# A change to a kernel

A Trainium2 kernel in Tile. Each change is traced through the code before it is run; then its result is given, and at the end why.

## The inputs

From the reference program:

~~~python
kernel_name = 'mk_adj_resnorm_d2_adj_256_fabafa'
def setup_inputs(seed: int = 0):
    np.random.seed(seed)
    _w = jnp.asarray
    def _rec_inputs():
        import jax
        import jax.numpy as jnp
        _gk = jax.random.key(seed)
        x = -0.0002928 + 1 * jax.random.normal(jax.random.fold_in(_gk, 1), (16, 1024, 256), jnp.float32)
        _a = jax.random.bernoulli(jax.random.fold_in(_gk, 2), 0.03125, (1024, 1024))
        _a = jnp.logical_or(_a, jnp.swapaxes(_a, -1, -2))
        _a = jnp.logical_or(_a, jnp.eye(1024, dtype=bool))
        _af = _a.astype(jnp.float32)
        _af = _af * jax.random.uniform(jax.random.fold_in(_gk, 3), (1024, 1024), jnp.float32, 0.05, 5.06092)
        adj = _af
        return x, adj
    x, adj = _rec_inputs()
    def _L0_gnn_setup():
        import jax, jax.numpy as jnp
        import numpy as np
        HEADS = 4
        key = jax.random.key(seed)
        k1, k2, k3 = jax.random.split(key, 3)
        B, N, C = (16, 1024, 256)
        x = jax.random.normal(k1, (B, N, C), dtype=jnp.float32)
        para = jnp.ones((1, C, 32, 32), dtype=jnp.float32)
        adj = jax.random.normal(k2, (N, N), dtype=jnp.float32)
        kv_w = jax.random.normal(k3, (C, 2 * C), dtype=jnp.float32) * 0.02
        return {'x': x, 'para': para, 'adj': adj, 'kv_w': kv_w}
    _L0_gnn_all = _L0_gnn_setup()
    _L0_gnn_in = {k: v for k, v in _L0_gnn_all.items() if k in ('para', 'kv_w', )}
    del _L0_gnn_all
    def _L1_gnn_setup():
        import jax, jax.numpy as jnp
        import numpy as np
        EPS = 1e-05
        def _batchnorm(x, gamma, beta):
            mu = jnp.mean(x, axis=0)
            var = jnp.var(x, axis=0)
            return (x - mu) * jax.lax.rsqrt(var + EPS) * gamma + beta
        key = jax.random.key(seed)
        ks = jax.random.split(key, 4)
        b, n, d, h, o = (32, 2048, 256, 512, 256)
        features = jax.random.normal(ks[0], (b, n, d), dtype=jnp.float32)
        A = jax.random.uniform(ks[1], (n, n), dtype=jnp.float32)
        lim1 = float(np.sqrt(6.0 / (d + h)))
        W1 = jax.random.uniform(ks[2], (h, d), minval=-lim1, maxval=lim1, dtype=jnp.float32)
        b1 = jnp.zeros((h,), jnp.float32)
        lim2 = float(np.sqrt(6.0 / (h + o)))
        W2 = jax.random.uniform(ks[3], (o, h), minval=-lim2, maxval=lim2, dtype=jnp.float32)
        b2 = jnp.zeros((o,), jnp.float32)
        g1 = jnp.ones((h,), jnp.float32)
        be1 = jnp.zeros((h,), jnp.float32)
        g2 = jnp.ones((o,), jnp.float32)
        be2 = jnp.zeros((o,), jnp.float32)
        return {'features': features, 'A': A, 'W1': W1, 'b1': b1, 'g1': g1, 'be1': be1, 'W2': W2, 'b2': b2, 'g2': g2, 'be2': be2}
    _L1_gnn_all = _L1_gnn_setup()
    _L1_gnn_in = {k: v for k, v in _L1_gnn_all.items() if k in ('W1', 'b1', 'g1', 'be1', 'W2', 'b2', 'g2', 'be2', )}
    del _L1_gnn_all
    return {
        "x": x,
        "adj": adj,
        "L0_gnn_para": _L0_gnn_in["para"],
        "L0_gnn_kv_w": _L0_gnn_in["kv_w"],
        "L1_gnn_W1": _L1_gnn_in["W1"],
        "L1_gnn_b1": _L1_gnn_in["b1"],
        "L1_gnn_g1": _L1_gnn_in["g1"],
        "L1_gnn_be1": _L1_gnn_in["be1"],
        "L1_gnn_W2": _L1_gnn_in["W2"],
        "L1_gnn_b2": _L1_gnn_in["b2"],
        "L1_gnn_g2": _L1_gnn_in["g2"],
        "L1_gnn_be2": _L1_gnn_in["be2"],
    }
~~~

## The kernel

This version passes the check below. Parts that the changes do not touch are left out, as marked.

~~~python
from contextlib import ExitStack
import numpy as np
import concourse.bass as bass
import concourse.tile as tile
from concourse import mybir
from concourse.masks import make_identity
from concourse._compat import with_exitstack
F32 = mybir.dt.float32
I32 = mybir.dt.int32
AF = mybir.ActivationFunctionType
ALU = mybir.AluOpType
AX = mybir.AxisListType
PSUM = bass.MemoryType.PSUM
DRAM = bass.MemoryType.DRAM
P = 128
HALF = 512
EPS = 1e-5
# ... lines 18 to 35 left out
):
    nc = tc.nc
    B, N, C = x.shape
    H = 4
    D = C // H
    NCH = N // P
    CC = C // P
    FH = W1.shape[0]
    HC = FH // P
    scale = float((1.0 + 1e-06) / (np.sqrt(D) + 1e-06))
    const = ctx.enter_context(tc.tile_pool(name="g_const", bufs=1))
    small = ctx.enter_context(tc.tile_pool(name="g_small", bufs=4))
    dram = ctx.enter_context(tc.tile_pool(name="g_scratch", bufs=1, space=DRAM))
    ps_s = ctx.enter_context(tc.tile_pool(name="g_ps_s", bufs=2, space=PSUM))
    ps_t = ctx.enter_context(tc.tile_pool(name="g_ps_t", bufs=2, space=PSUM))
    ps_o = ctx.enter_context(tc.tile_pool(name="g_ps_o", bufs=2, space=PSUM))
    def tile_s(name):
        return ps_s.tile([P, N], F32, tag="s", name=name)
    def tile_t(name):
        return ps_t.tile([P, HALF], F32, tag="t", name=name)
    def tile_o(name):
        return ps_o.tile([P, D], F32, tag="o", name=name)
    x1_d = [dram.tile([P, NCH, C], F32, tag=f"x1_{b}", name=f"x1_{b}") for b in range(B)]
# ... lines 59 to 67 left out
    def rsqrt(dst, src, eps):
        n = dst.shape[1]
        if eps:
            nc.gpsimd.tensor_scalar(dst, src, eps, None, ALU.add)
            src = dst
        nc.gpsimd.tensor_tensor(dst, src, mhalf[:, :n], ALU.pow)
    def layernorm(t, name):
        st = small.tile([P, NCH, 6], F32, tag="ln_st", name=f"st_{name}")
        mv = small.tile([P, NCH, 2], F32, tag="ln_mv", name=f"mv_{name}")
        rstd = small.tile([P, NCH], F32, tag="ln_rs", name=f"rs_{name}")
        for n in range(NCH):
            nc.vector.bn_stats(st[:, n, :], t[:, n, :])
            nc.vector.bn_aggr(mv[:, n, :], st[:, n, :])
        rsqrt(rstd, mv[:, :, 1], EPS)
        for n in range(NCH):
            nc.vector.tensor_scalar(
                t[:, n, :], t[:, n, :], mv[:, n, 0:1], rstd[:, n : n + 1], ALU.subtract, ALU.mult
            )
# ... lines 86 to 98 left out
    with (
        tc.tile_pool(name="g_l0c", bufs=1) as l0c,
        tc.tile_pool(name="g_xp", bufs=3) as xp,
        tc.tile_pool(name="g_xTp", bufs=2) as xTp,
        tc.tile_pool(name="g_crp", bufs=1) as crp,
        tc.tile_pool(name="g_wgp", bufs=NCH) as wgp,
        tc.tile_pool(name="g_qkv", bufs=2) as qkv,
        tc.tile_pool(name="g_pp", bufs=3) as pp,
        tc.tile_pool(name="g_ptp", bufs=3) as ptp,
    ):
        para_s = l0c.tile([P, CC, N], F32, name="para_s")
        kvw_s = l0c.tile([P, CC, 2 * C], F32, name="kvw_s")
        st = {}
# ... lines 112 to 120 left out
        def prologue(b):
            s = st[b]
            xt = s["x"]
            steps = []
            def step(f, *a):
                steps.append((f, a))
            def begin():
                s["xT"] = xTp.tile([P, CC, N], F32, tag="xT", name=f"xT_{b}")
                csum = small.tile([P, NCH], F32, tag="csum", name=f"csum_{b}")
                nc.vector.tensor_reduce(csum, xt, AX.X, ALU.add)
                s["ncol"] = small.tile([P, NCH], F32, tag="ncol", name=f"ncol_{b}")
                nc.vector.tensor_scalar(s["ncol"], csum, -1.0 / C, None, ALU.mult)
# ... lines 133 to 138 left out
                nc.vector.tensor_copy(s["xT"][:, c, half * HALF : (half + 1) * HALF], pt)
# ... lines 140 to 150 left out
                w = wgp.tile([P, N], F32, tag="wg", name=f"wg_{b}_{n}")
# ... lines 152 to 157 left out
            def graph_mm(c, part):
                if part == 0:
                    s["pg"] = tile_s(f"pg_{b}_{c}")
                    if c == 0:
                        s["qT"] = qkv.tile([P, CC, N], F32, tag="qT", name=f"qT_{b}")
                ps = s["pg"]
                for n in range(4 * part, 4 * part + 4):
                    for half in range(2):
                        hs = slice(half * HALF, (half + 1) * HALF)
                        nc.tensor.matmul(
                            ps[:, hs], xt[:, n, c * P : (c + 1) * P], s["wg", n][:, hs],
                            start=(n == 0), stop=(n == NCH - 1),
                        )
                if part == 1:
                    q = s["qT"][:, c, :]
                    nc.vector.scalar_tensor_tensor(
                        q, ps, -scale, para_s[:, c, :], op0=ALU.mult, op1=ALU.mult
                    )
                    nc.scalar.activation(q, q, AF.Relu)
# ... lines 177 to 254 left out
        def outputs(i):
# ... lines 256 to 265 left out
            if h == H - 1 and n == NCH - 1:
                layernorm(s["x"], f"l0_{b}")
                nc.gpsimd.dma_start(x1_d[b], s["x"])
                del st[b]
# ... lines 270 to 274 left out
        for i in range(len(units)):
# ... lines 276 to 284 left out
            if pending:
                f, a = pending.pop(0)
# ... lines 287 to 293 left out
    def transpose_weights(src, dst, rows, colsn, pool):
        t = pool.tile([P, rows // P, colsn], F32, name=f"wl_{rows}")
        nc.sync.dma_start(t, src.rearrange("(r p) c -> p r c", p=P))
        for c in range(colsn // P):
            pt = tile_t(f"pw_{rows}_{c}")
# ... lines 299 to 303 left out
    with (
        tc.tile_pool(name="g_wl", bufs=1) as wl,
        tc.tile_pool(name="g_ah", bufs=1) as ah,
        tc.tile_pool(name="g_x1p", bufs=3) as x1p,
        tc.tile_pool(name="g_aggp", bufs=2) as aggp,
        tc.tile_pool(name="g_hp", bufs=2) as hp,
    ):
# ... lines 311 to 318 left out
        for n in range(NCH):
            blk = adj_s[:, n, n * P : (n + 1) * P]
            nc.vector.tensor_add(blk, blk, ident)
            nc.vector.scalar_tensor_tensor(
                scr, blk, 1.0, ident, op0=ALU.mult, op1=ALU.mult, accum_out=diag[:, n : n + 1]
# ... lines 324 to 334 left out
        rsqrt(dinv, deg, 0.0)
        for n in range(NCH):
            nc.vector.tensor_scalar(adj_s[:, n, :], adj_s[:, n, :], dinv[:, n : n + 1], None, ALU.mult)
        for m in range(NCH):
            for half in range(2):
                pt = tile_t(f"pah_{m}_{half}")
# ... lines 341 to 344 left out
                nc.vector.tensor_scalar(
                    ahT[:, m, half * HALF : (half + 1) * HALF], pt, dinv[:, m : m + 1], None, ALU.mult
                )
        agg = {}
        def aggregate(b):
            xt = x1p.tile([P, NCH, C], F32, tag="x1", name=f"x1l_{b}")
            nc.sync.dma_start(xt, x1_d[b])
            t = aggp.tile([P, CC, N], F32, tag="agg", name=f"agg_{b}")
            for c in range(CC):
                ps = tile_s(f"pagg_{b}_{c}")
                for m in range(NCH):
                    for half in range(2):
                        hs = slice(half * HALF, (half + 1) * HALF)
                        nc.tensor.matmul(
                            ps[:, hs], xt[:, m, c * P : (c + 1) * P], ahT[:, m, hs],
# ... lines 360 to 363 left out
        def linear1(b):
            t = agg.pop(b)
            ht = hp.tile([P, HC, N], F32, tag="h", name=f"hw_{b}")
            for k in range(HC):
                ps = tile_s(f"ph_{b}_{k}")
                for c in range(CC):
                    for half in range(2):
                        hs = slice(half * HALF, (half + 1) * HALF)
# ... lines 372 to 375 left out
                nc.scalar.activation(ht[:, k, :], ps, AF.Identity, bias=cols["b1"][:, k : k + 1])
                for half in range(2):
                    nc.vector.bn_stats(
                        bn1_st[:, k, 2 * b + half, :], ht[:, k, half * HALF : (half + 1) * HALF]
# ... lines 380 to 387 left out
    def batchnorm_coeffs(stats, gamma, k, name):
        mv = const.tile([P, k, 2], F32, name=f"{name}_mv")
        sg = const.tile([P, k], F32, name=f"{name}_sg")
        for j in range(k):
            nc.vector.bn_aggr(mv[:, j, :], stats[:, j].rearrange("p a s -> p (a s)"))
        rsqrt(sg, mv[:, :, 1], EPS)
        nc.vector.tensor_mul(sg, sg, gamma)
        return mv, sg
    with tc.tile_pool(name="g_o2p", bufs=1) as o2p:
# ... lines 397 to 399 left out
        with tc.tile_pool(name="g_hl", bufs=3) as hl:
            mv1, sg1 = batchnorm_coeffs(bn1_st, cols["g1"], HC, "bn1")
            for b in range(B):
                ht = hl.tile([P, HC, N], F32, tag="hl", name=f"hl_{b}")
                nc.sync.dma_start(ht, h_d[b])
                for k in range(HC):
                    nc.vector.tensor_scalar(
                        ht[:, k, :], ht[:, k, :], mv1[:, k, 0:1], sg1[:, k : k + 1],
                        ALU.subtract, ALU.mult,
                    )
                    nc.scalar.activation(
                        ht[:, k, :], ht[:, k, :], AF.Relu, bias=cols["be1"][:, k : k + 1]
                    )
                for c in range(CC):
                    ps = tile_s(f"po2_{b}_{c}")
                    for k in range(HC):
                        for half in range(2):
                            hs = slice(half * HALF, (half + 1) * HALF)
# ... lines 418 to 421 left out
                    nc.scalar.activation(
                        o2T[b][:, c, :], ps, AF.Identity, bias=cols["b2"][:, c : c + 1]
                    )
                    for half in range(2):
                        nc.vector.bn_stats(
                            bn2_st[:, c, 2 * b + half, :],
                            o2T[b][:, c, half * HALF : (half + 1) * HALF],
                        )
        with tc.tile_pool(name="g_fin", bufs=4) as fin:
            mv2, sg2 = batchnorm_coeffs(bn2_st, cols["g2"], CC, "bn2")
            for b in range(B):
                xt = fin.tile([P, NCH, C], F32, tag="xf", name=f"xf_{b}")
                nc.sync.dma_start(xt, x1_d[b])
                for c in range(CC):
                    o = o2T[b][:, c, :]
                    nc.vector.tensor_scalar(
                        o, o, mv2[:, c, 0:1], sg2[:, c : c + 1], ALU.subtract, ALU.mult
                    )
                    nc.scalar.activation(o, o, AF.Identity, bias=cols["be2"][:, c : c + 1])
                for pair in range(NCH // 2):
                    pt = tile_t(f"pf_{b}_{pair}")
                    for j in range(2):
                        n = 2 * pair + j
# ... lines 445 to 449 left out
                    xs = xt[:, 2 * pair : 2 * pair + 2, :].rearrange("p n c -> p (n c)")
                    nc.vector.tensor_add(xs, pt, xs)
                layernorm(xt, f"l1_{b}")
                nc.gpsimd.dma_start(out[b].rearrange("(n p) c -> p n c", p=P), xt)
# ... lines 454 to 471 left out
):
    nc = tc.nc
    B, N, C = x.shape
    H = 4
    D = C // H
    NCH = N // P
    CC = C // P
    FH = W1.shape[0]
    HC = FH // P
    scale = float((1.0 + 1e-06) / (np.sqrt(D) + 1e-06))
    const = ctx.enter_context(tc.tile_pool(name="const", bufs=1))
    small = ctx.enter_context(tc.tile_pool(name="small", bufs=4))
    dram = ctx.enter_context(tc.tile_pool(name="scratch", bufs=1, space=DRAM))
# ... lines 485 to 491 left out
    def tile_s(name):
        return psum["s"].tile([P, N], F32, tag="s", name=name)
    def tile_t(name):
        return psum["t"].tile([P, HALF], F32, tag="t", name=name)
    def tile_o(name):
        return psum["o"].tile([P, HALF], F32, tag="o", name=name)
    x1_d = [dram.tile([P, NCH, C], F32, tag=f"x1_{b}", name=f"x1_{b}") for b in range(B)]
    c_d = [dram.tile([1, N], F32, tag=f"c_{b}", name=f"c_{b}") for b in range(B)]
    dinv_d = dram.tile([1, N], F32, tag="dinv", name="dinv")
    den_d = [dram.tile([H, HALF], F32, tag=f"den_{g}", name=f"den_{g}") for g in range(2 * B)]
# ... lines 502 to 510 left out
    def rsqrt(dst, src, eps):
        n = dst.shape[1]
        if eps:
            nc.gpsimd.tensor_scalar(dst, src, eps, None, ALU.add)
            src = dst
        nc.gpsimd.tensor_tensor(dst, src, mhalf[:, :n], ALU.pow)
    def layernorm(t, name):
        st = small.tile([P, NCH, 6], F32, tag="ln_st", name=f"st_{name}")
        mv = small.tile([P, NCH, 2], F32, tag="ln_mv", name=f"mv_{name}")
        rstd = small.tile([P, NCH], F32, tag="ln_rs", name=f"rs_{name}")
        for n in range(NCH):
            nc.vector.bn_stats(st[:, n, :], t[:, n, :])
            nc.vector.bn_aggr(mv[:, n, :], st[:, n, :])
        rsqrt(rstd, mv[:, :, 1], EPS)
        for n in range(NCH):
# ... lines 526 to 531 stand in the diff
            if b is None:
                nc.vector.tensor_add(dst, ps, src)
            else:
                nc.vector.scalar_tensor_tensor(dst, ps, b, src, op0=ALU.add, op1=ALU.add)
        up, low = bias or (None, None)
        def p1():
            t["a"] = bank(f"a_{name}")
            mm(1, t["a"], True)
            t["p1"] = temps("p1", name)
            nc.scalar.copy(t["p1"], t["a"])
# ... lines 542 to 546 left out
        def p2():
            mm(2, t["a"], False)
            if up is None:
                nc.scalar.copy(out[0], t["a"])
            else:
                nc.scalar.activation(out[0], t["a"], AF.Identity, bias=up)
# ... lines 553 to 577 left out
    H0, H1 = slice(0, HALF), slice(HALF, N)
    C0, C1 = slice(0, P), slice(P, C)
    M0, M1 = slice(0, NCH // 2), slice(NCH // 2, NCH)
# ... lines 581 to 589 left out
    xp = ctx.enter_context(tc.tile_pool(name="xp", bufs=3))
    graph = ExitStack()
    crp = graph.enter_context(tc.tile_pool(name="crp", bufs=1))
    wgp = graph.enter_context(tc.tile_pool(name="wgp", bufs=NCH))
    adjp = graph.enter_context(tc.tile_pool(name="adjp", bufs=1))
    xTp = graph.enter_context(tc.tile_pool(name="xTp", bufs=1))
    r_all = const.tile([P, B * H, 4, 2], F32, name="r_all")
    with (
        tc.tile_pool(name="l0c", bufs=1) as l0c,
        tc.tile_pool(name="qkv", bufs=2) as qkv,
        tc.tile_pool(name="pp", bufs=4) as pp,
        tc.tile_pool(name="accp", bufs=2) as accp,
        tc.tile_pool(name="rdp", bufs=1) as rdp,
        tc.tile_pool(name="op", bufs=3) as op,
    ):
        adj_s = adjp.tile([P, NCH, N], F32, tag="adj", name="adj_s")
        para_s = pap.tile([P, CC, N], F32, tag="pa", name="para_s")
        kvw_s = l0c.tile([P, CC, 2 * C], F32, name="kvw_s")
        st = {}
        def load_x(b):
            t = xp.tile([P, NCH, C], F32, tag="x", name=f"x_{b}")
            src = x[b].rearrange("(n p) c -> p n c", p=P)
            if b == 0:
                for n in range(0, NCH, 4):
                    nc.sync.dma_start(t[:, n : n + 4, :], src[:, n : n + 4, :])
            else:
                nc.sync.dma_start(t, src)
            st[b] = {"x": t}
# ... lines 618 to 626 left out
        def prologue(b):
            s = st[b]
            xt = s["x"]
            first, steps, side = [], [], []
            def step(f, *a):
                steps.append((f, a))
            def begin():
                csum = small.tile([P, NCH], F32, tag="csum", name=f"csum_{b}")
                nc.vector.tensor_reduce(csum, xt, AX.X, ALU.add)
                s["ccol"] = small.tile([P, NCH], F32, tag="ccol", name=f"ccol_{b}")
                nc.vector.tensor_scalar(s["ccol"], csum, 1.0 / C, None, ALU.mult)
                if b == 0:
                    return
                ncol = small.tile([P, NCH], F32, tag="ncol", name=f"ncol_{b}")
                nc.vector.tensor_scalar(ncol, csum, -1.0 / C, None, ALU.mult)
                nc.sync.dma_start(c_d[b].rearrange("o (n p) -> p (o n)", p=P), ncol)
# ... lines 643 to 650 stand in the diff
                for j in range(4):
# ... lines 652 to 658 stand in the diff
                    hs = slice(half * HALF, (half + 1) * HALF)
                    for c in range(CC):
                        nc.tensor.matmul(
                            s["crow"][:, hs], ncmat, s["xT"][:, c, hs],
                            start=(c == 0), stop=(c == CC - 1),
                        )
            def weights_abs(n):
                w = wgp.tile([P, N], F32, tag="wg", name=f"wg_{b}_{n}")
                nc.scalar.activation(w, s["crow"], AF.Abs, bias=s["ccol"][:, n : n + 1])
                s["wg", n] = w
            def weights_tanh(n):
                w = s["wg", n]
                nc.scalar.activation(w, w, AF.Tanh, scale=0.5)
            def weights_adj(n):
                w = s["wg", n]
# ... lines 674 to 693 stand in the diff
                    q, ps, -scale, para_s[:, c, hs], op0=ALU.mult, op1=ALU.mult
                )
                nc.scalar.activation(q, q, AF.Relu)
            def graph_first(n):
                if n == 0:
                    both = tile_s("pg_0_0")
                    s["pg"] = [both[:, H0], both[:, H1], tile_o("pg_0_1_0"), tile_o("pg_0_1_1")]
                    s["qT"] = qkv.tile([P, CC, N], F32, tag="qT", name="qT_0")
                for c in range(CC):
                    for half, hs in enumerate((H0, H1)):
                        nc.tensor.matmul(
                            s["pg"][2 * c + half], xt[:, n, c * P : (c + 1) * P], s["wg", n][:, hs],
                            start=(n == 0), stop=(n == NCH - 1),
                        )
                if n == NCH - 1:
                    for c in range(CC):
                        for half, hs in enumerate((H0, H1)):
                            queries(c, hs, s["pg"][2 * c + half])
            def keys(kc, half):
                if kc == 0 and half == 0:
                    s["kT"] = qkv.tile([P, CC, N], F32, tag="kT", name=f"kT_{b}")
                ps = tile_t(f"pk_{b}_{kc}_{half}")
                hs = slice(half * HALF, (half + 1) * HALF)
                for c in range(CC):
                    nc.tensor.matmul(
                        ps, kvw_s[:, c, kc * P : (kc + 1) * P], s["xT"][:, c, hs],
                        start=(c == 0), stop=(c == CC - 1),
                    )
                nc.scalar.copy(s["kT"][:, kc, hs], ps)
            def values(pair):
                if pair == 0:
                    s["v"] = qkv.tile([P, NCH, C], F32, tag="v", name=f"v_{b}")
                pt = tile_t(f"pv_{b}_{pair}")
                for j in range(2):
                    n = 2 * pair + j
                    for c in range(CC):
                        nc.tensor.matmul(
# ... lines 731 to 751 stand in the diff
                side.append((weights_abs, (n,)))
                side.append((weights_tanh, (n,)))
                if n:
                    side.append((weights_adj, (n - 1,)))
            side.append((weights_adj, (NCH - 1,)))
            return first, steps, side
        PAIRS = H // 2
        units = [
            (b, pr, qh, m) for b in range(B) for pr in range(PAIRS) for qh in range(2)
# ... lines 761 to 765 left out
        def scores(i):
            b, pr, qh, m = units[i]
            qT, kT = st[b]["qT"], st[b]["kT"]
            ps = tile_s(f"ps_{i}")
            for kh in range(2):
                for hd in range(2):
                    r = slice(hd * D, (hd + 1) * D)
                    ks = slice(m * P + kh * D, m * P + (kh + 1) * D)
                    nc.tensor.matmul(
                        ps[kh * D : (kh + 1) * D, hd * HALF : (hd + 1) * HALF], kT[r, pr, ks],
                        qT[r, pr, qh * HALF : (qh + 1) * HALF], start=True, stop=True,
# ... lines 777 to 780 left out
        def outputs(i):
            b, pr, qh, m = units[i]
            s, p = st[b], A.pop(i)
            if m == 0:
                G[b, pr, qh] = {
                    "po": [tile_o(f"po_{i}_{kh}") for kh in range(2)],
                    "acc": accp.tile([P, N], F32, tag="acc", name=f"acc_{i}"),
                }
            g = G[b, pr, qh]
            for hd in range(2):
                h = 2 * pr + hd
                for kh in range(2):
                    r = slice(kh * D, (kh + 1) * D)
                    nc.tensor.matmul(
                        g["po"][kh][hd * D : (hd + 1) * D, :], s["v"][r, m, h * D : (h + 1) * D],
                        p[r, hd * HALF : (hd + 1) * HALF], start=(m == 0), stop=(m == NCH - 1),
# ... lines 797 to 799 left out
            elif m == 1:
                nc.vector.tensor_add(g["acc"], g.pop("p0"), p)
            else:
                nc.vector.tensor_add(g["acc"], g["acc"], p)
            if m == NCH - 1:
                k = (b * PAIRS + pr) * 2 + qh
                g["oT"] = op.tile([P, HALF], F32, tag="oT", name=f"oT_{k}")
                nc.scalar.copy(g["oT"], g["po"][0])
                nc.vector.tensor_add(g["oT"], g["po"][1], g["oT"])
        def normalise(b, pr):
            k = b * PAIRS + pr
            den = tile_t(f"den_{k}")
            for i in range(4):
                nc.tensor.matmul(
                    den[i * 32 : (i + 1) * 32, :], ones[:, :32],
                    G[b, pr, i // 2]["acc"][:, (i % 2) * HALF : (i % 2 + 1) * HALF],
                    start=True, stop=True,
                )
            row = rdp.tile([P, HALF], F32, tag="drow", name=f"drow_{k}")
            nc.scalar.copy(row, den)
            for i in range(4):
                nc.sync.dma_start(den_d[k][i : i + 1, :], row[i * 32 : i * 32 + 1, :])
            for qh in range(2):
                col = small.tile([P, 4, 2], F32, tag="dcol", name=f"dcol_{k}_{qh}")
# ... lines 824 to 828 left out
                G[b, pr, qh]["col"] = col
        def residual(b, pr, qh):
            g, s = G.pop((b, pr, qh)), st[b]
            k = (b * PAIRS + pr) * 2 + qh
            nc.vector.reciprocal(r_all[:, k], g["col"])
            pt = tile_t(f"poT_{k}")
            for j in range(4):
                nc.tensor.transpose(
                    pt[:, j * P : (j + 1) * P], g["oT"][:, j * P : (j + 1) * P], ident
                )
            o = rdp.tile([P, 4, 2, D], F32, tag="o", name=f"o_{k}")
            nc.vector.tensor_mul(
                o, pt.rearrange("p (n h d) -> p n h d", h=2, d=D),
                r_all[:, k].unsqueeze(3).to_broadcast([P, 4, 2, D]),
# ... lines 843 to 852 stand in the diff
            del fs[:k]
        aht = {}
        wl = {}
        dg = const.tile([P, 7, NCH], F32, name="dg")
        rows, diag, colh, deg, dinv = dg[:, 0], dg[:, 1], dg[:, 2:4], dg[:, 4], dg[:, 5]
        scr = const.tile([P, P], F32, name="scr")
        def load_weights():
            t = xTp.tile([P, CC, N], F32, tag="xT", name="wl")
            wl["w1"] = t[:, 0, :].rearrange("p (r c) -> p r c", c=C)
# ... lines 862 to 864 left out
        def transpose_weights():
# ... lines 866 to 868 left out
            for c in range(CC):
                pt = tile_t(f"pw1_{c}")
# ... lines 871 to 875 left out
            for pair in range(HC // 2):
                pt = tile_t(f"pw2_{pair}")
                for j in range(2):
                    k = 2 * pair + j
# ... lines 880 to 884 left out
                nc.vector.tensor_copy(
                    wl["w2T"][:, 2 * pair : 2 * pair + 2, :].rearrange("p k c -> p (k c)"), pt
                )
        def adjacency_diagonal():
            for n in range(NCH):
                nc.vector.scalar_tensor_tensor(
                    scr, adj_s[:, n, n * P : (n + 1) * P], 1.0, ident,
                    op0=ALU.mult, op1=ALU.mult, accum_out=diag[:, n : n + 1],
                )
        def adjacency_rows(n):
            nc.vector.tensor_reduce(rows[:, n : n + 1], adj_s[:, n, :], AX.X, ALU.add)
        def transpose_adjacency(m, half):
            if half == 0:
                aht[m] = wgp.tile([P, N], F32, tag="wg", name=f"ahT_{m}")
            pt = tile_t(f"pah_{m}_{half}")
# ... lines 900 to 903 left out
            nc.scalar.activation(
                aht[m][:, half * HALF : (half + 1) * HALF], pt, AF.Identity,
                accum_out=colh[:, half, m : m + 1],
            )
        def degrees():
# ... lines 909 to 912 left out
            rsqrt(dinv, deg, 0.0)
# ... lines 914 to 920 left out
        def scale_adjacency(m):
            nc.vector.scalar_tensor_tensor(
                aht[m], aht[m], dinv[:, m : m + 1], aht["row"], op0=ALU.mult, op1=ALU.mult
            )
        def adjacency_sums(i):
            if i == 0:
                aht["T"] = adjp.tile([P, 4, NCH // 2, HALF], F32, tag="adj", name="aT")
            lo, hi = aht[i], aht[i + NCH // 2]
            right_sums(
                nc.vector, [aht["T"][:, q, i, :] for q in range(4)],
                lo[:, H0], lo[:, H1], hi[:, H0], hi[:, H1],
            )
        x1l = {}
        def load_x1l(b):
            x1l[b] = xp.tile([P, NCH, C], F32, tag="x", name=f"x1l_{b}")
            nc.sync.dma_start(x1l[b], x1_d[b])
        agg = {}
        def aggregate_first(m):
            if m == 0:
                agg[0] = xTp.tile([P, CC, N], F32, tag="xT", name="agg_0")
                agg["ps"] = [tile_s(f"pagg_{c}") for c in range(CC)]
            for c in range(CC):
                for hs in (H0, H1):
                    nc.tensor.matmul(
                        agg["ps"][c][:, hs], x1l[0][:, m, c * P : (c + 1) * P], aht[m][:, hs],
                        start=(m == 0), stop=(m == NCH - 1),
                    )
            if m == NCH - 1:
                for c in range(CC):
                    nc.scalar.copy(agg[0][:, c, :], agg["ps"][c])
# ... lines 951 to 958 stand in the diff
            next_first, next_steps, next_side = prologue(1)
# ... lines 960 to 966 stand in the diff
                if n:
# ... lines 968 to 984 stand in the diff
                6: [(transpose_adjacency, (m, h)) for m in (4, 5) for h in (0, 1)],
                8: [(transpose_adjacency, (m, h)) for m in (6, 7) for h in (0, 1)],
                5: [(load_x1l, (0,))],
                7: [(load_x1l, (1,))],
                9: [(degrees, ())],
                10: [(transpose_weights, ())],
                12: [(add_identity, ())],
# ... lines 992 to 1001 stand in the diff
                for i in bursts[j]:
                    scores(i)
                if u == 0:
                    steps, side = next_steps, next_side
# ... lines 1006 to 1045 stand in the diff
        mv = const.tile([P, k, 2], F32, name=f"{name}_mv")
        sg = const.tile([P, k], F32, name=f"{name}_sg")
        sh = const.tile([P, k], F32, name=f"{name}_sh")
        def coefficients(j):
            g, s = sg[:, j : j + 1], sh[:, j : j + 1]
            nc.vector.bn_aggr(mv[:, j, :], stats[:, j].rearrange("p a s -> p (a s)"))
            rsqrt(g, mv[:, j, 1:2], EPS)
            nc.gpsimd.tensor_tensor(g, g, gamma[:, j : j + 1], ALU.mult)
            nc.gpsimd.tensor_tensor(s, mv[:, j, 0:1], g, ALU.mult)
            nc.gpsimd.tensor_tensor(s, beta[:, j : j + 1], s, ALU.subtract)
        return coefficients, sg, sh
    with (
        tc.tile_pool(name="ps8", bufs=8, space=PSUM) as ps8,
        tc.tile_pool(name="strt", bufs=1) as strt,
        tc.tile_pool(name="strs", bufs=2) as strs,
        tc.tile_pool(name="aggp", bufs=1) as aggp,
        tc.tile_pool(name="hp", bufs=2) as hp,
# ... lines 1063 to 1065 left out
    ):
        def bank(name):
            return ps8.tile([P, HALF], F32, tag="bank", name=name)
        def temps(k):
            return lambda key, name: strt.tile([P, HALF], F32, tag=f"{key}{k}", name=f"{key}_{name}")
        bn1_st = strt.tile([P, HC, 2 * B, 6], F32, name="bn1_st")
        wS = strt.tile([P, 4, C], F32, name="wS")
        F0, F1 = slice(0, C), slice(C, FH)
# ... lines 1074 to 1078 left out
        def x1_sums(b):
            x1S[b] = strs.tile([P, 4, NCH // 2, P], F32, tag="x1S", name=f"x1S_{b}")
            xt = x1l[b]
            left_sums(
                nc.gpsimd, [x1S[b][:, i] for i in range(4)],
                xt[:, M0, C0], xt[:, M1, C0], xt[:, M0, C1], xt[:, M1, C1],
            )
        def aggregate(b):
            pool, tag = (aggp, "agg") if b % 2 else (xTp, "xT")
            t = agg[b] = pool.tile([P, CC, N], F32, tag=tag, name=f"agg_{b}")
            xt, S, aT = x1l[b], x1S[b], aht["T"]
            def mm(k, ps, start):
                for i in range(NCH // 2):
                    lo, hi = aht[i], aht[i + NCH // 2]
                    left, right = {
                        1: (xt[:, i, C0], lo[:, H0]),
                        2: (xt[:, i + NCH // 2, C0], hi[:, H0]),
                        3: (S[:, 3, i, :], hi[:, H1]),
                        4: (xt[:, i + NCH // 2, C1], aT[:, 3, i, :]),
# ... lines 1098 to 1105 left out
            out = (t[:, 0, H0], t[:, 0, H1], t[:, 1, H0], t[:, 1, H1])
            return products(f"agg{b}", bank, out, mm, temps("a"), None)
        def linear1(b):
            t = agg.pop(b)
            ht = hp.tile([P, HC, N], F32, tag="h", name=f"hw_{b}")
            tT = strs.tile([P, 4, HALF], F32, tag="tT", name=f"tT_{b}")
            right_sums(
                nc.vector, [tT[:, i, :] for i in range(4)],
                t[:, 0, H0], t[:, 0, H1], t[:, 1, H0], t[:, 1, H1],
            )
            steps = []
            for g in range(2):
                up, low = g, 2 + g
                def mm(k, ps, start, g=g):
                    f0 = slice(g * P, (g + 1) * P)
                    f1 = slice(C + g * P, C + (g + 1) * P)
                    left, right = {
                        1: (w1T[:, 0, f0], t[:, 0, H0]),
                        2: (w1T[:, 1, f0], t[:, 1, H0]),
                        3: (wS[:, 3, f0], t[:, 1, H1]),
# ... lines 1126 to 1131 left out
                places = ((up, H0, 0), (up, H1, 1), (low, H0, 0), (low, H1, 1))
                out = [ht[:, k, hs] for k, hs, _ in places]
                bias = (cols["b1"][:, up : up + 1], cols["b1"][:, low : low + 1])
                steps += products(f"h{b}_{g}", bank, out, mm, temps("h"), bias)
                def stats(places=places, out=out):
                    for (k, _, half), o in zip(places, out):
                        nc.vector.bn_stats(bn1_st[:, k, 2 * b + half, :], o)
                steps.append(stats)
            steps.append(lambda: nc.gpsimd.dma_start(h_d[b], ht))
            return steps
# ... lines 1142 to 1155 left out
        def run_linear(steps, k):
            while steps and k:
                name = steps[0].__name__
                steps.pop(0)()
                k -= name.startswith("p")
            while steps and not steps[0].__name__.startswith("p"):
                steps.pop(0)()
        x1_sums(1)
        lin = linear1(0)
        for b in range(1, B):
# ... lines 1166 to 1174 left out
            steps = aggregate(b)
            for i, step in enumerate(steps):
                step()
                if i == len(steps) - 1 and b < B - 1:
# ... lines 1179 to 1186 left out
        def scale_shift1(h, k):
            nc.scalar.activation(
                h, h, AF.Relu, bias=sh1[:, k : k + 1], scale=sg1[:, k : k + 1]
            )
        t = agg.pop(B - 1)
        ht = hp.tile([P, HC, N], F32, tag="h", name=f"hw_{B - 1}")
        for k in range(HC):
            ps = [bank(f"ph_{k}_{half}") for half in range(2)]
            for c in range(CC):
                for half, hs in enumerate((H0, H1)):
# ... lines 1197 to 1202 left out
            for half, hs in enumerate((H0, H1)):
                nc.scalar.activation(
                    ht[:, k, hs], ps[half], AF.Identity, bias=cols["b1"][:, k : k + 1]
                )
                nc.vector.bn_stats(bn1_st[:, k, 2 * (B - 1) + half, :], ht[:, k, hs])
# ... lines 1208 to 1213 left out
    with tc.tile_pool(name="o2p", bufs=1) as o2p:
# ... lines 1215 to 1219 left out
        def load_x1(b, pool, tag):
            xf[b] = pool.tile([P, NCH, C], F32, tag=tag, name=f"xf_{b}")
            nc.sync.dma_start(xf[b], x1_d[b])
        coefficients2, sg2, sh2 = batchnorm(bn2_st, cols["g2"], cols["be2"], CC, "bn2")
        with (
            tc.tile_pool(name="hl", bufs=2) as hl,
# ... lines 1226 to 1228 left out
        ):
# ... lines 1230 to 1235 left out
            for b in range(B):
# ... lines 1237 to 1241 left out
                h = hs_of.pop(b)
                for c in range(CC):
                    ps = tile_s(f"po2_{b}_{c}")
                    for k in range(HC):
                        for hs in (H0, H1):
# ... lines 1247 to 1250 left out
                    if b == B - 1 and c == CC - 1:
                        for hs in (H0, H1):
                            nc.scalar.activation(
                                o2T[b][:, c, hs], ps[:, hs], AF.Identity,
                                bias=cols["b2"][:, c : c + 1],
# ... lines 1256 to 1260 left out
                    for half, hs in enumerate((H0, H1)):
                        nc.vector.bn_stats(bn2_st[:, c, 2 * b + half, :], o2T[b][:, c, hs])
# ... lines 1263 to 1267 left out
        with (
            tc.tile_pool(name="fin2", bufs=4) as fin2,
            tc.tile_pool(name="ps_held", bufs=3, space=PSUM) as ps_held,
            tc.tile_pool(name="ps_sum", bufs=2, space=PSUM) as ps_sum,
# ... lines 1272 to 1274 left out
        ):
            for b in range(3, 7):
                load_x1(b, fin2, "xf")
            def scale_shift(b):
                for hs in (H0, H1) if b == 0 else (slice(0, N),):
                    for c in range(CC):
                        o = o2T[b][:, c, hs]
                        nc.scalar.activation(
                            o, o, AF.Identity, bias=sh2[:, c : c + 1], scale=sg2[:, c : c + 1]
                        )
            held = {}
            def add_x1(b, pair):
                if b not in held:
                    held[b] = ps_held.tile([P, N], F32, tag="held", name=f"held_{b}")
                nc.tensor.matmul(
                    held[b][:, (pair - 2) * HALF : (pair - 1) * HALF], ident,
                    xf[b][:, 2 * pair : 2 * pair + 2, :].rearrange("p n c -> p (n c)"),
                    start=True, stop=False, skip_group_check=True,
                )
            def residual2(b):
                xt = xf[b]
                st = small.tile([P, NCH, 6], F32, tag="ln_st", name=f"st_l1_{b}")
                for pair in range(2):
                    pt = ps_sum.tile([P, HALF], F32, tag="sum", name=f"pf_{b}_{pair}")
                    for j in range(2):
                        n = 2 * pair + j
# ... lines 1301 to 1325 left out
                rstd, nmr, dif, var = (w[:, k, :] for k in range(4))
# ... lines 1327 to 1338 left out
            def finish(b, rstd, nmr):
                xt, hx = xf.pop(b), held.pop(b)
# ... lines 1341 to 1365 left out
def kernel_body(tc: tile.TileContext, *args):
    with tc.tile_pool(name="flag", bufs=1, space=DRAM) as flag:
# ... lines 1368 to 1377 left out
def kernel(**inputs):
# ... lines 1379 to 1385 left out
    for name in _INS:
        a = _np.ascontiguousarray(inputs[name])
        arrays[f"in_{name}_dram"] = a
        args.append(nc.dram_tensor(f"in_{name}_dram", a.shape, _mybir.dt.from_np(a.dtype), kind="ExternalInput").ap())
    for i, (shape, dtype) in enumerate(_OUTS):
        dt = _mybir.dt.from_np(_np.dtype(dtype))
        args.append(nc.dram_tensor(f"out_{i}_dram", shape, dt, kind="ExternalOutput").ap())
# ... lines 1393 to 1396 left out
~~~

## The check

Each version is built for the chip and then run in the instruction-level simulator with its race detector on. The run must end, and the outputs must be finite and agree with the reference within bounds. A version can fail by a data race, a semaphore race, a deadlock, NaN or inf, wrong values, a read of memory that it has not written, or a refusal by the build. The simulator fills memory that was never written with NaN and refuses most reads of bytes that still belong to an earlier tile. Tile gives a tile its slot at its first write; tiles of one tag take their slots in the order in which the code first writes them, while other ready work may be reordered; a deadlock over slots is found when the kernel is built.

## Change 1, to the kernel above

~~~diff
--- before.py
+++ after.py
@@ -526,6 +526,25 @@
             nc.vector.tensor_scalar(
                 t[:, n, :], t[:, n, :], mv[:, n, 0:1], rstd[:, n : n + 1], ALU.subtract, ALU.mult
             )
+    def layernorm_steps(t, name):
+        st = small.tile([P, NCH, 6], F32, tag="ln_st", name=f"st_{name}")
+        mv = small.tile([P, NCH, 2], F32, tag="ln_mv", name=f"mv_{name}")
+        rstd = small.tile([P, NCH], F32, tag="ln_rs", name=f"rs_{name}")
+        nmr = small.tile([P, NCH], F32, tag="ccol", name=f"nm_{name}")
+        def statistics():
+            for n in range(NCH):
+                nc.vector.bn_stats(st[:, n, :], t[:, n, :])
+                nc.vector.bn_aggr(mv[:, n, :], st[:, n, :])
+            rsqrt(rstd, mv[:, :, 1], EPS)
+            nc.gpsimd.tensor_tensor(nmr, mv[:, :, 0], rstd, ALU.mult)
+            nc.gpsimd.tensor_scalar(nmr, nmr, -1.0, None, ALU.mult)
+        def apply():
+            for n in range(NCH):
+                nc.scalar.activation(
+                    t[:, n, :], t[:, n, :], AF.Identity,
+                    bias=nmr[:, n : n + 1], scale=rstd[:, n : n + 1],
+                )
+        return statistics, apply
     def products(name, bank, out, mm, temps, bias):
         t = {}
         def add(dst, ps, src, b):
@@ -643,8 +662,6 @@
                 s["crow"] = crp.tile([P, N], F32, tag="crow", name=f"crow_{b}")
                 nc.sync.dma_start(s["crow"], c_d[b][0].partition_broadcast(P))
             def transpose_x(c, half):
-                if c == 0 and half == 0 and b:
-                    begin()
                 if c == 0 and half == 0:
                     s["xT"] = xTp.tile([P, CC, N], F32, tag="xT", name=f"xT_{b}")
                 pt = tile_t(f"pxT_{b}_{c}_{half}")
@@ -652,7 +669,8 @@
                     nc.tensor.transpose(
                         pt[:, j * P : (j + 1) * P], xt[:, 4 * half + j, c * P : (c + 1) * P], ident
                     )
-                nc.vector.tensor_copy(s["xT"][:, c, half * HALF : (half + 1) * HALF], pt)
+                copy = nc.scalar.copy if half and b else nc.vector.tensor_copy
+                copy(s["xT"][:, c, half * HALF : (half + 1) * HALF], pt)
             def row_of_means():
                 s["crow"] = tile_s("crow_0")
                 for half in range(2):
@@ -674,20 +692,18 @@
                 nc.vector.scalar_tensor_tensor(
                     w, w, 1.0, adj_s[:, n, :], op0=ALU.subtract, op1=ALU.mult
                 )
-            def graph_mm(c, half, part):
-                if part == 0:
-                    s["pg"] = tile_t(f"pg_{b}_{c}_{half}")
-                    if c == 0 and half == 0:
+            def graph_mm(c, n):
+                if n == 0:
+                    s["pg"] = tile_s(f"pg_{b}_{c}")
+                    if c == 0:
                         s["qT"] = qkv.tile([P, CC, N], F32, tag="qT", name=f"qT_{b}")
-                ps = s["pg"]
-                hs = slice(half * HALF, (half + 1) * HALF)
-                for n in (2 * part, 2 * part + 1):
+                for hs in (H0, H1):
                     nc.tensor.matmul(
-                        ps, xt[:, n, c * P : (c + 1) * P], s["wg", n][:, hs],
+                        s["pg"][:, hs], xt[:, n, c * P : (c + 1) * P], s["wg", n][:, hs],
                         start=(n == 0), stop=(n == NCH - 1),
                     )
-                if part == 3:
-                    queries(c, hs, ps)
+                if n == NCH - 1:
+                    queries(c, slice(0, N), s["pg"])
             def queries(c, hs, ps):
                 q = s["qT"][:, c, hs]
                 nc.vector.scalar_tensor_tensor(
@@ -731,21 +747,20 @@
                             pt[:, j * C : (j + 1) * C], s["xT"][:, c, n * P : (n + 1) * P],
                             kvw_s[:, c, C : 2 * C], start=(c == 0), stop=(c == CC - 1),
                         )
-                nc.vector.tensor_copy(
-                    s["v"][:, 2 * pair : 2 * pair + 2, :].rearrange("p n c -> p (n c)"), pt
-                )
+                copy = nc.scalar.copy if pair % 2 and b else nc.vector.tensor_copy
+                copy(s["v"][:, 2 * pair : 2 * pair + 2, :].rearrange("p n c -> p (n c)"), pt)
             for i in range(2 * CC):
                 first.append((transpose_x, (i // 2, i % 2) if b else (i % 2, i // 2)))
             if b == 0:
                 first += [(begin, ()), (row_of_means, ())]
+            else:
+                first.insert(0, (begin, ()))
             for i in range(4):
                 step(values, i)
                 step(keys, i // 2, i % 2)
-            for c in range(CC):
-                for half in range(2):
-                    for part in range(4):
-                        if b:
-                            step(graph_mm, c, half, part)
+            for c in range(CC if b else 0):
+                for n in range(NCH):
+                    step(graph_mm, c, n)
             for n in range(NCH if b == 0 else 0):
                 step(graph_first, n)
             for n in range(NCH):
@@ -843,10 +858,13 @@
             )
             xs = s["x"][:, 4 * qh : 4 * qh + 4, pr * P : (pr + 1) * P]
             nc.gpsimd.tensor_tensor(xs, xs, o.rearrange("p n h d -> p n (h d)"), ALU.add)
+        def statistics_x1(b):
+            statistics, st[b]["ln"] = layernorm_steps(st[b]["x"], f"l0_{b}")
+            statistics()
         def finish_x1(b):
-            xt = st.pop(b)["x"]
-            layernorm(xt, f"l0_{b}")
-            nc.gpsimd.dma_start(x1_d[b], xt)
+            s = st.pop(b)
+            s["ln"]()
+            nc.gpsimd.dma_start(x1_d[b], s["x"])
         def run(fs, k):
             for f, a in fs[:k]:
                 f(*a)
@@ -951,8 +969,6 @@
         BURST = 2
         bursts = [range(i, i + BURST) for i in range(0, len(units), BURST)]
         PERB = PER // BURST
-        FULL = (0, 4, 6, 8, 10, 12)
-        SIDE = {13: 2, 14: 2, 15: 2, 1: 2, 2: 2, 3: 2}
         with tc.manual_schedule(engines={mybir.EngineType.PE, mybir.EngineType.Activation, mybir.EngineType.DVE}):
             first, steps, side = prologue(0)
             run(first, 6)
@@ -960,7 +976,7 @@
             for _ in range(8):
                 run(steps, 1)
                 run(side, 2)
-            run(next_first, 4)
+            run(next_first, 5)
             for n in range(NCH):
                 run(side, 2)
                 run(steps, 1)
@@ -968,17 +984,18 @@
                     run(next_side, 3)
             run(next_side, 99)
             run(next_steps, 8)
-            full, sums, late = {}, {}, {}
+            full, sums, late = [], [], []
             def back(j):
                 for i in bursts[j]:
                     outputs(i)
                 b, pr, qh, m = units[bursts[j][-1]]
                 if m == NCH - 1 and qh == 1:
-                    sums.setdefault(j + 1, []).append((normalise, (b, pr)))
+                    sums.append((normalise, (b, pr)))
                     for q in range(2):
-                        full.setdefault(j + 5, []).append((residual, (b, pr, q)))
+                        full.append((residual, (b, pr, q)))
                     if pr == PAIRS - 1:
-                        late.setdefault(j + 6, []).append((finish_x1, (b,)))
+                        late.append((statistics_x1, (b,)))
+                        late.append((finish_x1, (b,)))
             last = {
                 0: [(transpose_adjacency, (m, h)) for m in (0, 1) for h in (0, 1)],
                 4: [(transpose_adjacency, (m, h)) for m in (2, 3) for h in (0, 1)],
@@ -992,10 +1009,13 @@
                 15: [(scale_adjacency, (0,))],
             }
             before_last = {
-                6: [(adjacency_rows, (n,)) for n in (0, 1, 2)] + [(load_weights, ())],
-                8: [(adjacency_rows, (n,)) for n in (3, 4, 5)],
-                10: [(adjacency_rows, (n,)) for n in (6, 7)],
-                12: [(adjacency_diagonal, ())],
+                6: [(load_weights, ())],
+                8: [(adjacency_rows, (n,)) for n in (0, 1, 2, 3)],
+                10: [(adjacency_rows, (4,))],
+                11: [(adjacency_rows, (5,))],
+                12: [(adjacency_rows, (6,))],
+                13: [(adjacency_rows, (7,))],
+                15: [(adjacency_diagonal, ())],
             }
             for j in range(len(bursts)):
                 b, u = j // PERB, j % PERB
@@ -1006,40 +1026,55 @@
                     next_first, next_steps, next_side = [], [], []
                 if j:
                     back(j - 1)
-                run(late.get(j, []), 9)
                 if u == 5 and b + 2 < B:
                     load_x(b + 2)
                     next_first, next_steps, next_side = prologue(b + 2)
-                if u in FULL:
-                    if u >= 10:
-                        run(next_first, 1)
-                    for _ in range(4 if b or u > 4 else 0):
+                if u == 0:
+                    for i in range(7):
+                        if b:
+                            run(steps, 1)
+                            run(side, 1 if i < 4 else 2)
+                        if i == 1:
+                            run(sums, 1)
+                        if i in (2, 3, 5):
+                            run(full, 1)
+                    run(side, 99)
+                    run(full, 1)
+                elif u == 4:
+                    run(late, 1)
+                    keys_last = steps[:1] if b else []
+                    del steps[: len(keys_last)]
+                    for n in range(NCH):
                         run(steps, 1)
-                        if u <= 4:
-                            run(side, 2)
-                    if u >= 10:
-                        run(next_first, 1)
-                    run(full.get(j, []), 9)
-                elif u > 12:
-                    run(next_side, SIDE[u])
-                else:
-                    run(side, SIDE.get(u, 0))
+                        if n == 3:
+                            run(late, 1)
+                    run(keys_last, 1)
+                elif u == 8:
+                    run(next_first, 3)
+                    for n in range(NCH):
+                        run(steps, 1)
+                        if n == 3:
+                            run(next_first, 2)
+                    run(sums, 1)
+                elif u > 8:
+                    run(next_side, 2)
                 if b == B - 2:
                     run(before_last.get(u, []), 9)
                 if b == B - 1:
                     run(last.get(u, []), 9)
-                run(sums.get(j, []), 9)
             j = len(bursts)
             back(j - 1)
             for m in range(NCH):
                 if m + 1 < NCH:
                     scale_adjacency(m + 1)
                 aggregate_first(m)
-                run(sums.get(j + m - 1, []), 9)
-                run(full.get(j + m, []), 9)
+                if m == 1:
+                    run(sums, 1)
+                if m == 4:
+                    run(full, 2)
             for i in range(NCH // 2):
                 adjacency_sums(i)
-            run(late.get(j + 5, []), 9)
+            run(late, 2)
     attention_psum.close()
     w1T, w2T = wl["w1T"], wl["w2T"]
     def batchnorm(stats, gamma, beta, k, name):
~~~

### Trace

1. Hunks in diff order.
 - `layernorm_steps`: new; takes `ln_st`, `ln_mv`, `ln_rs` and a fourth tile `nmr` under tag "ccol" (small, 4 slots, [P, 8]); statistics on VectorE and GpSimd, apply on ScalarE.
 - `transpose_x`: `begin()` call removed; half 1 evacuated by `nc.scalar.copy` when b is nonzero.
 - `graph_mm(c, n)`: accumulator moves from `tile_t` ([P, 512]) to `tile_s` ([P, 1024]); one step per n.
 - `values`: odd pairs evacuated by ScalarE; `first` gets `begin` at index 0 for b > 0; steps become 8 + 16.
 - `statistics_x1` / `finish_x1`: layernorm split in two.
 - `FULL`, `SIDE` removed; `run(next_first, 5)`.
 - `full`, `sums`, `late`: dicts keyed by burst become plain queues.
 - `before_last`: adjacency work spread over other bursts.
 - Main loop: work placed at u == 0, 4, 8 and u > 8; the tail pops the queues.

2. `layernorm_steps`. Does `nmr` collide with the live `ccol` columns? First writes under the tag run ccol_0, ccol_1, ccol_2 (b=0, u=8), nm_0 (b=1, u=4), ccol_3 (b=1, u=8). ccol_3 reuses ccol_0, whose readers, `weights_abs` of batch 0, ran in the opening phase. Four slots suffice there. The sign is right: nmr = -mean*rstd, and `apply` computes rstd*t + nmr, the ScalarE form func(scale*in + bias) that the Trainium skill gives on its ScalarE page. All operands are in SBUF. Closed.

3. `begin` and the transposes. For b > 0 `first` is [begin, t(0,0), t(0,1), t(1,0), t(1,1)], five entries. The opening runs 5; u == 8 runs 3 and then 2. All five run, `begin` first, so `ccol` and the `c_d` row precede the `weights_abs` calls at u = 9. `load_x(b + 2)` at u == 5 supplies `xt` before u == 8. Closed by the counts.

4. `graph_mm`. For c = 0, n = 0 sets start and n = 7 sets stop; each half of the [P, 1024] tile is its own bank, so the two groups do not clear each other's has_written bits. All eight n run inside one u, and `queries(c, slice(0, N), s["pg"])` evacuates with matching [P, 1024] shapes. The two score tiles before it are emptied by ScalarE work belonging to earlier `scores` calls, whose exact lines are left out. No fault on the printed lines.

5. Counts. Prologue 1: the opening runs 8 value/key steps, leaving 16; b=0 spends 8 at u=4 and 8 at u=8. Prologue 2: at b=1, u=0 seven steps run; `keys_last` takes the eighth at u=4; then 8 + 8. Side: 24 entries, 14 over u = 9..15, the remaining 10 as 4*1 + 3*2 at u=0. The eight `wg` slots of the previous batch are last read by `graph_mm(1, 7)` at u=8, before u=9 writes. `xT` (one slot) is last read by `keys_last` at u=4, before the transposes at u=8 and `load_weights` at u=6. Closed.

6. `late`: is x released before `load_x(b + 2)`? At b=1, `statistics_x1(0)` opens u=4 and `finish_x1(0)` runs at n == 3 of u=4; the load of x_3 is at u=5, into x_0's slot. Ordered.

7. `sums` and the `acc` slots (accp, 2). Units run (b, pr, qh, m) with 8 m each, two per burst, so PERB = 16. Pair pr=0 ends at burst 7, and `back(7)` is called at u=8, which also runs `run(sums, 1)`. The third `acc` is first written at m == 1, unit 17, in `back(8)` at u=9. `normalise(b, 0)` has been issued already. Closed.

8. `full` and the `oT` slots. How many `oT` are alive before the first `residual`? The pool is `tc.tile_pool(name="op", bufs=3) as op`, one tag, and the write is `nc.scalar.copy(g["oT"], g["po"][0])` at m == NCH - 1. For batch 0:
 - oT_0: unit 7, burst 3, `back(3)` at u=4.
 - oT_1: unit 15, `back(7)` at u=8.
 - oT_2: unit 23, `back(11)` at u=12.
 - oT_3: unit 31, `back(15)` at b=1, u=0.
 The only reader that ends an `oT` is the transpose in `residual`. In the main loop `run(full, 1)` stands only in the `u == 0` branch: at i = 2, 3, 5 and once after. At b=0, u=0 the queue is empty; u=8 runs only `sums`. So `residual(0, 0, 0)` first runs at b=1, u=0, i=2, after `back(15)`. Four tiles need slots and there are three. The removed code queued it at j+5 = burst 12, where only oT_0, oT_1 and oT_2 existed.

9. Can the machine get past it? PE, Activation and DVE are under `tc.manual_schedule`, hence in code order. At b=1, u=0:
 - ScalarE reaches the copy into oT_3 and waits for oT_0's slot.
 - VectorE then stops at `nc.vector.tensor_add(g["oT"], g["po"][1], g["oT"])`, which needs that copy.
 - TensorE must reach `residual(0, 0, 0)`'s transposes of oT_0. Before them come, each with a `tile_t`: `values(0)` (i=0), `keys(0, 0)` and the `normalise` den (i=1), `values(1)` (i=2, since `run(steps, 1)` precedes `run(full, 1)`), then the residual's own `pt`.
 - Emptying those needs VectorE (`values(0)`) or ScalarE (`keys`, den, `values(1)`) instructions queued behind the stopped ones.

 Could enough `tile_t` slots let TensorE through? The count of `tile_t` slots is left out. PSUM has 8 banks of 2 KiB per the Trainium skill's PSUM page. `graph_first` holds one `tile_s` (2 banks) and two `tile_o` (2 banks) at once, so at most 4 banks remain for `tile_t`. The residual's `pt` is the fifth tile with none emptied. TensorE stops before the transpose of oT_0 whatever the hidden count. The cycle is oT_3 copy -> release of oT_0 -> residual transpose -> `tile_t` evacuation -> oT_3 copy.

10. Remaining places. `before_last` covers rows 0..7 and the diagonal once each. `dcol` holds four columns in four slots. In the tail, `run(full, 2)` would leave two of the last batch's four residuals unrun: at b=15, u=0 the queue is drained of batch 14, then batch 15 adds four and only m == 4 pops two. Correction to that: the steps-free `u == 0` branch does not recur for batch 15, so its pops total two, and `late` would proceed without the other two. That is a second fault, met only if the build got that far.

11. Forecast: the `oT` cycle is certain with three slots and in-order engines, and is met at the first batch change, when the kernel is built. The missing tail residuals rank behind it. A slot deadlock is expected.

Verdict before the run: it deadlocks (chance of passing: 3 in 100).

### Result

The version deadlocked.

~~~text
DeadlockException: Deadlock detected!
Tile x_3_1311 (needed by I-1312, InstDMACopy from kernel.py::635) is waiting for a slot of tag 'x' of pool 'xp' (bufs=3); all of that tag's slots are held by x_0_207, x_1_212, x_2_655.
Tile oT_3_1020 (needed by I-1021, InstTensorCopy from kernel.py::822) is waiting for a slot of tag 'oT' of pool 'op' (bufs=3); all of that tag's slots are held by oT_0_606, oT_1_729, oT_2_909.
Tile den_1_1038 (needed by I-1039, InstMatmult from kernel.py::828) is waiting for a slot of tag 't' of pool 'ps_t' (bufs=2); all of that tag's slots are held by pk_2_0_0_1033, pv_2_0_1024.
If the tiles on a line above must be live at the same time, raise bufs= for their tag or give some of them another tag.
  line 1428, in kernel: with _tile.TileContext(nc) as tc:
~~~

## Trying a fix

Steps 8 and 9 found this: the message's oT_3_1020 waits on oT_0_606, oT_1_729 and oT_2_909; den_1_1038 behind pk_2_0_0_1033 and pv_2_0_1024, and x_3_1311, are stopped behind it. Popping two residuals at u == 12 also mends step 10's short tail.

~~~diff
--- before.py
+++ after.py
@@ -1059,4 +1059,6 @@
                 elif u > 8:
                     run(next_side, 2)
+                    if u == 12:
+                        run(full, 2)
                 if b == B - 2:
                     run(before_last.get(u, []), 9)
~~~

At u == 12 both residuals of pair 0 read oT_0 and oT_1, so at most three oT live and oT_3 finds a slot. Pair 1's two run at the next u == 0, or in the tail, where two pops now suffice. No tile is added; the two pt tiles fit ps_t's two slots. The normalise of u == 8 already precedes them. Left-out lines and a fault hidden by the deadlock remain the risk. Chance of passing: 87 in 100.

The patched version passed the check.

The pass confirms that the `oT` deadlock is gone and that the outputs agree, though the patched version was not run on a chip. The patch cures both faults; no run showed the tail fault alone. It gives up the grouping of four residuals at `u == 0`, whose last two pops now find an empty queue. A fourth slot in `op`, with four pops in the tail, is another place to mend, untested.

## Why change 1 failed

A slot stays held until its tile's last reader, and engines under `tc.manual_schedule` keep code order, so a reader that stands in the code after the write waiting for its slot, and behind work blocked by that wait, cannot release it. Before the change, `full.setdefault(j + 5, [])` ran the first pair's residuals at burst 12, ahead of the fourth `oT`. A plain queue also keeps whatever its pops do not reach.

On a chip. The build stops while the instructions are being ordered, so no program exists and nothing reaches a chip.

The trace in hindsight. The forecast of a deadlock was right, by the real cause: step 8 counted the tiles against the slots and step 9 closed the cycle.

Step 9 bounded the left-out count of `tile_t` slots at four; the message gives two, so TensorE stops at the `normalise` tile, the third of the list, ahead of the residual's fifth. Step 4 rested on left-out score evacuations; the message names no such tile.

Step 10's second fault holds on the printed lines: batch 15 queues four residuals and pops two, leaving `residual(15, 1, 0)` and `residual(15, 1, 1)` unrun. The failing version never got that far. The patched version lacks the fault: two run at `u == 12` and two in the tail.

To carry over. When work queued by burst number becomes a plain queue drained at fixed points, count, for each tag whose tiles the queued work reads last, the tiles live before each drain against `bufs`, and count pushes against pops for the last batch.
